# A change to a kernel

A Trainium2 kernel in raw Bass. Each change is traced through the code before it is run; then its result is given, and at the end why.

## The inputs

From the reference program:

~~~python
kernel_name = 'mk_gnn_resnorm_d4_gnn_r32_0ce99b'
~~~

The reference program's inputs, by name, type and shape:

~~~text
x: float32 [3125, 128]
src: int32 [50000]
dst: int32 [50000]
edge_attr_128: float32 [50000, 128]
edge_attr_4: float32 [50000, 4]
edge_attr_8: float32 [50000, 8]
edge_type_32: int32 [50000]
node_type_16: int32 [3125]
L0_gnn_Wk: float32 [2, 16, 128, 128]
L0_gnn_Wq: float32 [2, 16, 128, 128]
L0_gnn_Wv: float32 [2, 16, 128, 128]
L0_gnn_Wa: float32 [2, 16, 128, 128]
L0_gnn_Watt: float32 [2, 8, 32, 16, 16]
L0_gnn_Wmsg: float32 [2, 8, 32, 16, 16]
L0_gnn_pri: float32 [2, 8, 32]
L0_gnn_skip: float32 [2, 16]
L0_gnn_ln_g: float32 [2, 128]
L0_gnn_ln_b: float32 [2, 128]
L0_gnn_ff_w: float32 [128, 128]
L0_gnn_ff_b: float32 [128]
L1_gnn_We: float32 [128, 128]
L1_gnn_be: float32 [128]
L1_gnn_W1: float32 [256, 128]
L1_gnn_b1: float32 [128]
L1_gnn_W2: float32 [128, 128]
L1_gnn_b2: float32 [128]
L2_gnn_W_up_s: float32 [32, 32]
L2_gnn_W_up_v: float32 [32, 32]
L2_gnn_A1: float32 [8, 64]
L2_gnn_b1: float32 [64]
L2_gnn_A2: float32 [64, 64]
L2_gnn_b2: float32 [64]
L2_gnn_A3: float32 [64, 128]
L2_gnn_W_out_s: float32 [64, 32]
L2_gnn_W_out_v: float32 [64, 32]
L3_gnn_W1: float32 [128, 128]
L3_gnn_b1: float32 [128]
L3_gnn_g1: float32 [128]
L3_gnn_bt1: float32 [128]
L3_gnn_W2: float32 [128, 128]
L3_gnn_b2: float32 [128]
L3_gnn_g2: float32 [128]
L3_gnn_bt2: float32 [128]
~~~

## The kernel

This version passes the check below. Parts that the changes do not touch are left out, as marked.

~~~python
from contextlib import ExitStack
import concourse.bass as bass
import concourse.mybir as mybir
F32, I32, BF16, U8 = mybir.dt.float32, mybir.dt.int32, mybir.dt.bfloat16, mybir.dt.uint8
ALU = mybir.AluOpType
ACT = mybir.ActivationFunctionType
AX = mybir.AxisListType
P = 128
N, E = 3125, 50000
NT = -(-N // P)
NP = NT * P
W = 512
J = W // P
G = 98
EP = G * W
CH = 400
NC = NP // CH
TILES = EP // P
NTYPES, RELS, HEADS, HS, LAYERS = 16, 32, 8, 16, 2
BIG = 1.0e30
FAR = 1.0e6
class Stage:
# ... lines 23 to 26 left out
    def sb(self, name, shape, dt=F32):
        return self.stack.enter_context(self.nc.sbuf_tensor(f"{self.tag}_{name}", shape, dt))
    def ps(self, name, shape=(P, W)):
        return self.stack.enter_context(self.nc.psum_tensor(f"{self.tag}_{name}", list(shape), F32))
    def sem(self, name):
        s = self.nc.alloc_semaphore(f"{self.tag}_{name}")
        self.sems.append(s)
        return s
    def block(self):
        return self.stack.enter_context(self.nc.Block())
# ... lines 37 to 44 left out
def groups(eng, step, tail=None):
    for g in range(6):
        step(g // 4, g % 4)
    turns = (G - 2) // 4
    with eng.Fori(1, turns if tail is None else turns - 1) as q:
        step(q, 2)
        step(q, 3)
        step(q + 1, 0)
# ... lines 53 to 61 stand in the diff
        done[0] += 1
        ins.then_inc(sem, 1)
        eng.wait_ge(sem, done[0])
    return link
def constants(nc, K):
    with Stage(nc, "cst") as s:
        made = s.sem("made")
# ... lines 69 to 72 left out
        block = s.block()
        @block.gpsimd
        def _(pool):
            link = linked(pool, made)
            link(nc.gpsimd.memset(K.ident[:, :], 0.0))
            link(nc.gpsimd.affine_select(out=K.ident[:, :], in_=K.ident[:, :], compare_op=ALU.not_equal,
# ... lines 79 to 99 left out
def graph_index(nc, K, D):
    C = EP // P
    with Stage(nc, "idx") as s:
        loaded, made, coarse_in, fetched, back = (s.sem(x) for x in ("loaded", "made", "coarse", "fetched", "back"))
# ... lines 104 to 110 left out
        bias = s.sb("bias", [P, C], BF16)
# ... lines 112 to 123 left out
        block = s.block()
# ... lines 125 to 146 left out
        def _(pool):
            nc.gpsimd.iota(node_i[:, :], pattern=[[P, NT]], base=0, channel_multiplier=1).then_inc(fetched, 1)
            pool.wait_ge(made, 12)
            for k in range(2):
                for t in range(NT):
                    nc.gpsimd.indirect_dma_start(
                        fine[:, k, t, :], None, D.dst.rearrange("(t c) -> t c", c=P),
                        bass.IndirectOffsetOnAxis(ap=tile_i[:, k, t:t + 1], axis=0)).then_inc(fine_in, 16)
# ... lines 155 to 186 left out
def clear_edge_rows(nc, D):
    per = EP // P // 8
    with Stage(nc, "clr") as s:
        zeroed, stored = s.sem("zeroed"), s.sem("stored")
        zero = s.sb("zero", [P, per * P])
        block = s.block()
        @block.vector
        def _(dve):
            nc.vector.memset(zero[:, :], 0.0).then_inc(zeroed, 1)
        @block.sync
        def _(sp):
            sp.wait_ge(zeroed, 1)
            q = D.query_rows.rearrange("(p c) d -> p (c d)", p=P)
            for k in range(8):
                sp.dma_start(q[:, k * per * P:(k + 1) * per * P], zero[:, :]).then_inc(stored, 16)
            sp.wait_ge(stored, 8 * 16)
def to_rows(nc, K, tag, x, rows=None, dram=None, width=P, col=0, start=None, limit=None):
    with Stage(nc, tag) as s:
        turned, copied, stored = s.sem("turned"), s.sem("copied"), s.sem("stored")
        rows = rows or s.sb("rows", [P, NT, P])
        bank = [s.ps(f"bank{i}") for i in range(2)]
        n = -(-NT // J)
        block = s.block()
        @block.tensor
        def _(pe):
            for k in range(n):
                if k >= 2:
                    pe.wait_ge(copied, k - 1)
                for t in range(k * J, min(NT, k * J + J)):
                    last = nc.tensor.transpose(bank[k % 2][:, (t - k * J) * P:(t - k * J + 1) * P],
                                               x[:, t * P:(t + 1) * P], K.ident[:, :])
                last.then_inc(turned, 1)
        @block.scalar
        def _(act):
            for k in range(n):
                m = min(NT, k * J + J) - k * J
                act.wait_ge(turned, k + 1)
                nc.scalar.activation(rows[:, k * J:k * J + m, :].rearrange("p t d -> p (t d)"),
                                     bank[k % 2][:, 0:m * P], ACT.Copy).then_inc(copied, 1)
        if dram is not None and start is None:
            @block.sync
            def _(sp):
                view = dram.rearrange("(t p) d -> p t d", p=P)
                for k in range(n):
                    m = min(NT, k * J + J) - k * J
                    sp.wait_ge(copied, k + 1)
                    sp.dma_start(view[:, k * J:k * J + m, col:col + P], rows[:, k * J:k * J + m, :]).then_inc(stored, 16)
                sp.wait_ge(stored, 16 * n)
        if start is not None:
            @block.gpsimd
            def _(pool):
                for t in range(NT):
                    if t % J == 0:
                        pool.wait_ge(copied, t // J + 1)
                    nc.gpsimd.indirect_dma_start(dram, bass.IndirectOffsetOnAxis(ap=start[:, t:t + 1], axis=0),
                                                 rows[:, t, :], None, bounds_check=limit,
                                                 oob_is_err=False).then_inc(stored, 16)
                pool.wait_ge(stored, 16 * NT)
def ends(nc, K, D, tag, out, per_head=False):
    src, width = (D.att_sums, P + HEADS) if per_head else (D.sums, P)
    with Stage(nc, tag) as s:
        fetched, ready, turned, copied, made = (s.sem(x) for x in ("fetched", "ready", "turned", "copied", "made"))
        rows = s.sb("rows", [P, NT, width])
# ... lines 250 to 253 left out
        block = s.block()
        @block.gpsimd
        def _(pool):
            for t in range(NT):
                nc.gpsimd.indirect_dma_start(rows[:, t, :], None, src,
                                             bass.IndirectOffsetOnAxis(ap=K.end[:, t:t + 1], axis=0)).then_inc(fetched, 16)
# ... lines 260 to 275 left out
        def _(pe):
            pe.wait_ge(ready, 1)
            for k in range(n):
                if k >= 2:
                    pe.wait_ge(copied, k - 1)
                for t in range(k * J, min(NT, k * J + J)):
                    last = nc.tensor.transpose(bank[k % 2][:, (t - k * J) * P:(t - k * J + 1) * P],
                                               scaled[:, t, :], K.ident[:, :])
                last.then_inc(turned, 1)
        @block.scalar
        def _(act):
            for k in range(n):
                m = min(NT, k * J + J) - k * J
                act.wait_ge(turned, k + 1)
                nc.scalar.activation(out[:, k * W:k * W + m * P], bank[k % 2][:, 0:m * P], ACT.Copy).then_inc(copied, 1)
def linear(nc, K, tag, out, terms, bias=None, func=ACT.Identity, row_term=None, prepare=None):
    with Stage(nc, tag) as s:
        loaded, summed, done = s.sem("loaded"), s.sem("summed"), s.sem("done")
# ... lines 294 to 300 left out
        block = s.block()
# ... lines 302 to 326 left out
        def _(act):
            if bias is not None:
                act.wait_ge(loaded, loads)
            for c in range(NC):
                act.wait_ge(summed, c + 1)
                nc.scalar.activation(out[:, c * CH:(c + 1) * CH], acc[c % 2][:, 0:CH], func,
                                     bias=b[:, 0:1] if bias is not None else 0.0).then_inc(done, 1)
def layernorm(nc, K, tag, x, out, gain=None, shift=None, add=None, mix=None):
    with Stage(nc, tag) as s:
        loaded, added, meaned, centred, squared, varied, rooted, inverted, scaled = (
            s.sem(x) for x in ("loaded", "added", "meaned", "centred", "squared", "varied", "rooted", "inverted", "scaled"))
# ... lines 338 to 347 left out
        block = s.block()
# ... lines 349 to 351 left out
        def _(sp):
            if affine:
                sp.dma_start(gb[:, 0:1], gain.rearrange("(p o) -> p o", o=1)).then_inc(loaded, 16)
                sp.dma_start(gb[:, 1:2], shift.rearrange("(p o) -> p o", o=1)).then_inc(loaded, 16)
# ... lines 356 to 421 left out
        loaded, masked, used, summed, copied = (s.sem(x) for x in ("loaded", "masked", "used", "summed", "copied"))
# ... lines 423 to 425 left out
        block = s.block()
        @block.sync
        def _(sp):
            for m in range(M):
                sp.dma_start(w[:, m, :, :], weights[m].rearrange("t d o -> d t o")).then_inc(loaded, 16)
# ... lines 431 to 456 left out
        def _(act):
            with act.Fori(0, NC) as c:
                act.wait_ge(used, (c + 1) * NTYPES)
                for m in range(M):
                    nc.scalar.activation(outs[m][:, bass.ds(c * CH, CH)], acc[m][:, 0:CH], ACT.Copy).then_inc(copied, 1)
def sum_edges(nc, K, D, tag, table=None, linear_in=None, radial=False):
    with Stage(nc, tag) as s:
        idx_in = [s.sem(f"idx_in{k}") for k in range(4)]
        msg_in = [s.sem(f"msg_in{k}") for k in range(4)]
        stored = [s.sem(f"stored{k}") for k in range(4)]
        began, turned, scanned, turned_back, copied = (s.sem(x) for x in ("began", "turned", "scanned", "turned_back", "copied"))
        idx = [s.sb(f"idx{k}", [P, J], I32) for k in range(4)]
        rows = [s.sb(f"rows{k}", [P, W]) for k in range(4)]
        run = [s.sb(f"run{u}", [P, W]) for u in range(2)]
# ... lines 471 to 474 left out
            loaded, zeroed, hid1, lit1, hid2, lit2 = (s.sem(x) for x in ("loaded", "zeroed", "hid1", "lit1", "hid2", "lit2"))
# ... lines 476 to 484 left out
        sums = D.sums.rearrange("(g j p) d -> g p j d", j=J, p=P)
        block = s.block()
        def store(sp, k, g):
            sp.wait_ge(copied, g + 1)
            sp.dma_start(sums[bass.ds(g, 1), :, :, :].rearrange("g p j d -> (g p) j d"), out[k][:, :, :]).then_inc(stored[k], 16)
# ... lines 490 to 527 left out
        if table is not None:
            @block.gpsimd
            def _(pool):
                def step(q, k):
# ... lines 532 to 541 left out
        def _(pe):
            def step(q, k):
                g = q * 4 + k
                u = k % 2
                if table is not None:
# ... lines 547 to 549 left out
                    for j in range(J):
                        last = nc.tensor.transpose(msg[u][:, j * P:(j + 1) * P], rows[k][:, j * P:(j + 1) * P], K.ident[:, :])
# ... lines 552 to 566 left out
            def turn_back(h, v, early):
                pe.wait_ge(scanned, h + 1)
                if not early:
                    pe.wait_ge(copied, h - 1)
                for j in range(J):
                    last = nc.tensor.transpose(back[v][:, j * P:(j + 1) * P], run[v][:, j * P:(j + 1) * P], K.ident[:, :])
                last.then_inc(turned_back, 1)
# ... lines 574 to 581 left out
        def _(dve):
            if radial:
                nc.vector.memset(a2[:, 64:P], 0.0).then_inc(zeroed, 1)
            def step(q, k):
# ... lines 586 to 602 left out
        def _(act):
            def step(q, k):
                g = q * 4 + k
                act.wait_ge(turned_back, g + 1)
                if not first(q, k, 4):
                    act.wait_ge(stored[k], q * 16)
                nc.scalar.activation(out[k][:, :, :].rearrange("p j d -> p (j d)"), back[k % 2][:, :], ACT.Copy).then_inc(copied, 1)
# ... lines 610 to 635 left out
def relation_table(nc, K, D, tag, layer, key, value):
    Q = 4
    with Stage(nc, tag) as s:
        loaded, zeroed, put, ready, product, evac_k, evac_v = (
            s.sem(x) for x in ("loaded", "zeroed", "put", "ready", "product", "evac_k", "evac_v"))
        node_in = s.sem("node_in")
        stored = [s.sem(f"stored{q}") for q in range(Q)]
# ... lines 643 to 649 left out
        block = s.block()
        @block.gpsimd
        def _(pool):
            nc.gpsimd.memset(wk[:, :, :], 0.0).then_inc(zeroed, 1)
            nc.gpsimd.memset(wv[:, :, :], 0.0).then_inc(zeroed, 1)
# ... lines 655 to 690 left out
        def _(act):
            def tile(t):
                if not isinstance(t, int):
                    act.wait_ge(product, t * 16)
                nc.scalar.activation(kv[:, 0, :], key[:, bass.ds(t * P, P)], ACT.Copy).then_inc(node_in, 1)
                nc.scalar.activation(kv[:, 1, :], value[:, bass.ds(t * P, P)], ACT.Copy).then_inc(node_in, 1)
                for c in range(8):
                    act.wait_ge(product, t * 16 + 2 * c + 2)
                    if not isinstance(t, int):
                        act.wait_ge(stored[c // 2], t * 16)
                    nc.scalar.activation(part[c // 2][:, (c % 2) * 4:(c % 2) * 4 + 4, P:2 * P],
                                         bank[(2 * c + 1) % 8][:, :].rearrange("p (r d) -> p r d", d=P), ACT.Copy).then_inc(evac_v, 1)
# ... lines 703 to 706 left out
        def _(pe):
            pe.wait_ge(ready, 1)
            def tile(t):
                pe.wait_ge(node_in, t * 2 + 2)
                for c in range(8):
                    for k, (w, evac) in enumerate(((wk, evac_k), (wv, evac_v))):
                        if not (isinstance(t, int) and c < 4):
# ... lines 714 to 719 left out
def attention(nc, K, D, tag):
    V = P + HEADS
    with Stage(nc, tag) as s:
        idx_in, rows_in, query_in, bias_in, stored = ([s.sem(f"{x}{k}") for k in range(4)] for x in
                                                      ("idx_in", "rows_in", "query_in", "bias_in", "stored"))
        q_turned, k_turned, v_turned, v_copied, spread, multiplied, shifted, largest, difference, relued, weighted = (
            s.sem(x) for x in ("q_turned", "k_turned", "v_turned", "v_copied", "spread", "multiplied", "shifted",
                               "largest", "difference", "relued", "weighted"))
        began = s.sem("began")
        before, messaged, summed, turned_back, copied = (s.sem(x) for x in ("before", "messaged", "summed", "turned_back", "copied"))
        idx = [s.sb(f"idx{k}", [P, J], I32) for k in range(4)]
        rows = [s.sb(f"rows{k}", [P, J, 2 * P]) for k in range(4)]
# ... lines 732 to 744 stand in the diff
        out = [s.sb(f"out{k}", [P, J, V]) for k in range(4)]
        pq, pk, pv, pshift, pback, pden = (s.ps(x) for x in ("pq", "pk", "pv", "pshift", "pback", "pden"))
        pdiff = [s.ps(f"pdiff{u}") for u in range(2)]
        rows_d = D.query_rows.rearrange("(g j p) d -> g p j d", j=J, p=P)
        sums = D.att_sums.rearrange("(g j p) d -> g p j d", j=J, p=P)
        kvrow = D.kvrow.rearrange("(g j p) -> g p j", j=J, p=P)
# ... lines 751 to 778 stand in the diff
                g = q * 4 + k
                pool.wait_ge(idx_in[k], q * 16 + 16)
                if not first(q, k, 4):
                    pool.wait_ge(v_turned, g - 3)
                pool.sem_inc(began, 1)
                for j in range(J):
                    nc.gpsimd.indirect_dma_start(rows[k][:, j, :], None, D.table,
                                                 bass.IndirectOffsetOnAxis(ap=idx[k][:, j:j + 1], axis=0)).then_inc(rows_in[k], 16)
# ... lines 787 to 793 stand in the diff
                    pe.wait_ge(spread, g)
                for j in range(J):
                    last = nc.tensor.transpose(pq[:, j * P:(j + 1) * P], query[k][:, j, :], K.ident[:, :])
# ... lines 797 to 813 stand in the diff
                for j in range(J):
                    nc.tensor.transpose(pback[:, j * P:(j + 1) * P], run[u][:, j * P:(j + 1) * P], K.ident[:, :])
# ... lines 816 to 860 stand in the diff
                if not first(q, k, 2):
                    dve.wait_ge(multiplied, g - 1)
                if not first(q, k, 1):
                    dve.wait_ge(spread, g)
# ... lines 865 to 924 stand in the diff
            s.sem(x) for x in ("loaded", "gated", "hot", "spread", "lit", "done", "mixed"))
        skip = s.sb("skip", [NTYPES, 1])
        gate = s.sb("gate", [NTYPES, 1])
        gates = s.sb("gates", [NTYPES, P])
        onehot = s.sb("onehot", [NTYPES, NP])
# ... lines 930 to 932 left out
        block = s.block()
        @block.sync
        def _(sp):
            sp.dma_start(skip[:, :], D.L0_gnn_skip[layer, :].rearrange("(p o) -> p o", o=1)).then_inc(loaded, 16)
        @block.tensor
        def _(pe):
            pe.wait_ge(hot, 2)
            for c in range(NC):
                if c >= 2:
                    pe.wait_ge(mixed, 2 * (c - 1))
                nc.tensor.matmul(alpha[c % 2][:, 0:CH], gates[:, :], onehot[:, c * CH:(c + 1) * CH], start=True, stop=True).then_inc(spread_, 1)
        @block.scalar
        def _(act):
            act.wait_ge(loaded, 16)
            nc.scalar.activation(gate[:, :], skip[:, :], ACT.Sigmoid).then_inc(gated, 1)
            for c in range(NC):
                if c >= 2:
                    act.wait_ge(mixed, 2 * (c - 1))
                nc.scalar.activation(lifted[:, c % 2, :], new[:, c * CH:(c + 1) * CH], ACT.Silu).then_inc(lit, 1)
        @block.vector
        def _(dve):
            dve.wait_ge(gated, 1)
            nc.vector.tensor_copy(gates[:, :], gate[:, :].broadcast_to([NTYPES, P])).then_inc(hot, 1)
            nc.vector.tensor_scalar(onehot[:, :], K.ntype[0:NTYPES, :], K.pid[0:NTYPES, 0:1], None, ALU.is_equal).then_inc(hot, 1)
            for c in range(NC):
# ... lines 958 to 961 left out
                nc.vector.tensor_tensor(diff[:, c % 2, :], lifted[:, c % 2, :], old[:, part], ALU.subtract).then_inc(mixed, 1)
                dve.wait_ge(spread_, c + 1)
                dve.wait_ge(mixed, 2 * c + 1)
                nc.vector.tensor_tensor(diff[:, c % 2, :], diff[:, c % 2, :], alpha[c % 2][:, 0:CH], ALU.mult).then_inc(mixed, 1)
# ... lines 966 to 969 left out
        block = s.block()
        @block.vector
        def _(dve):
            nc.vector.tensor_tensor(out[:, :], a[:, :], b[:, :], op or ALU.add)
def degree_scale(nc, K, D):
    with Stage(nc, "deg") as s:
        loaded, made, rooted = s.sem("loaded"), s.sem("made"), s.sem("rooted")
        deg = s.sb("deg", [P, NP])
        block = s.block()
        @block.sync
        def _(sp):
            sp.dma_start(deg[:, :], D.degree.partition_broadcast(P)).then_inc(loaded, 16)
        @block.scalar
        def _(act):
            act.wait_ge(loaded, 16)
            nc.scalar.activation(deg[:, :], deg[:, :], ACT.Sqrt, bias=K.ones[:, 0:1]).then_inc(rooted, 1)
        @block.vector
        def _(dve):
            dve.wait_ge(rooted, 1)
            nc.vector.reciprocal(K.isd[:, :], deg[:, :]).then_inc(made, 1)
def batch_norm(nc, K, D, tag, sums, own, bias, gain, shift, out, relu):
    with Stage(nc, tag) as s:
        loaded, made, squared, rooted = (s.sem(x) for x in ("loaded", "made", "squared", "rooted"))
# ... lines 993 to 996 left out
        block = s.block()
        @block.sync
        def _(sp):
            for i, v in enumerate((bias, gain, shift)):
                sp.dma_start(cols[:, i:i + 1], v.rearrange("(p o) -> p o", o=1)).then_inc(loaded, 16)
# ... lines 1002 to 1019 left out
        def _(act):
            act.wait_ge(made, 8)
            nc.scalar.activation(st[:, 2:3], st[:, 1:2], ACT.Sqrt, scale=1.0 / N, bias=K.eps[:, 0:1]).then_inc(rooted, 1)
# ... lines 1023 to 1025 left out
        zeroed, loaded, made = s.sem("zeroed"), s.sem("loaded"), s.sem("made")
        tmp = [s.sb(f"tmp{i}", [P, 32]) for i in range(2)]
        block = s.block()
        @block.gpsimd
        def _(pool):
            for m in (up, *down, *tmp):
                nc.gpsimd.memset(m[:, :], 0.0).then_inc(zeroed, 1)
# ... lines 1033 to 1054 left out
def messages(nc, K, D, tag, down):
    with Stage(nc, tag) as s:
        idx_in, rows_in, edge_in, hidden_in, out_y_in, stored = ([s.sem(f"{x}{k}") for k in range(4)] for x in
                                                                 ("idx_in", "rows_in", "edge_in", "hidden_in", "out_y_in", "stored"))
        began, loaded, ones_set, scaled, turned, upcopied, radial, multiplied, mapped, graded, added, scanned, turned_back, copied = (
# ... lines 1060 to 1063 left out
        rows = [s.sb(f"rows{k}", [P, J, P]) for k in range(4)]
# ... lines 1065 to 1069 left out
        prod = [s.sb(f"prod{k}", [P, W]) for k in range(2)]
        vec = s.sb("vec", [P, W])
        total = s.sb("total", [P, W])
        run = [s.sb(f"run{u}", [P, W]) for u in range(2)]
# ... lines 1074 to 1078 left out
        sums = D.sums.rearrange("(g j p) d -> g p j d", j=J, p=P)
        block = s.block()
        @block.sync
        def _(sp):
# ... lines 1083 to 1085 left out
            def store(k, g):
                sp.wait_ge(copied, g + 1)
                sp.dma_start(sums[bass.ds(g, 1), :, :, :].rearrange("g p j d -> (g p) j d"), out[k][:, :, :]).then_inc(stored[k], 16)
            def step(q, k):
                g = q * 4 + k
                at = sp.snap(g * W) if not isinstance(g, int) else g * W
# ... lines 1092 to 1109 left out
            for k in range(4):
                sp.wait_ge(stored[k], 16 * len(range(k, G, 4)))
        @block.gpsimd
        def _(pool):
            for k in range(4):
                nc.gpsimd.memset(out_y[k][0:32, :], 1.0).then_inc(ones_set, 1)
            def step(q, k):
# ... lines 1117 to 1121 left out
                for j in range(J):
                    nc.gpsimd.indirect_dma_start(rows[k][:, j, :], None, D.rows,
                                                 bass.IndirectOffsetOnAxis(ap=idx[k][:, j:j + 1], axis=0)).then_inc(rows_in[k], 16)
            groups(pool, step)
        @block.tensor
        def _(pe):
            def turn(q, k):
                g = q * 4 + k
                u = k % 2
                for n in range(2):
# ... lines 1132 to 1134 left out
                    for j in range(J):
                        last = nc.tensor.transpose(pu[n][:, j * P:(j + 1) * P], sc[u][n][:, j, :], K.ident[:, :])
                    last.then_inc(turned, 1)
            def weigh(q, k):
                g = q * 4 + k
                pe.wait_ge(hidden_in[k], q * 16 + 16)
                for n in range(2):
                    if not first(q, k, 1):
                        pe.wait_ge(multiplied, 2 * g + n - 1)
                    nc.tensor.matmul(pr[n][:, :], a3[n][:, :], hidden[k][:, :], start=True, stop=True).then_inc(radial, 1)
            def turn_back(u, g, early):
                pe.wait_ge(scanned, g + 1)
                if not early:
                    pe.wait_ge(copied, g)
# ... lines 1149 to 1162 stand in the diff
                turn_back(k % 2, g, first(q, k, 1))
            pe.wait_ge(loaded, 16 * 8)
            turn(0, 0)
            turn(0, 1)
            weigh(0, 0)
            groups(pe, step, tail=step)
        @block.scalar
        def _(act):
            def copy_up(q, k):
                g = q * 4 + k
                for n in range(2):
                    act.wait_ge(turned, 2 * g + n + 1)
                    if not first(q, k, 2):
                        act.wait_ge(multiplied, 2 * (g - 1) + n - 1)
                    nc.scalar.activation(un[k % 2][n][:, :], pu[n][:, :], ACT.Copy).then_inc(upcopied, 1)
            def copy_out(k, h, uses):
                act.wait_ge(turned_back, h + 1)
# ... lines 1180 to 1186 stand in the diff
                copy_out(k, g, q)
            copy_up(0, 0)
            copy_up(0, 1)
            groups(act, step, tail=step)
        @block.vector
        def _(dve):
            def scale(q, k):
# ... lines 1194 to 1199 left out
                nc.vector.tensor_tensor(sc[u][0][:, :, :], rows[k][:, :, :],
                                        edge[k][:, :, 0:1].broadcast_to([P, J, P]), ALU.mult).then_inc(scaled, 1)
                nc.vector.tensor_tensor(sc[u][1][:, :, :].rearrange("p j (b c) -> p j b c", c=32),
                                        rows[k][:, :, :].rearrange("p j (b c) -> p j b c", c=32),
                                        edge[k][:, :, 1:5].unsqueeze(3).broadcast_to([P, J, 4, 32]), ALU.mult).then_inc(scaled, 1)
            def finish(q, k, u, g, early):
# ... lines 1206 to 1209 left out
                nc.vector.tensor_tensor(vec[:, :], pm[1][:, :], out_y[k][:, :], ALU.mult).then_inc(graded, 1)
# ... lines 1211 to 1213 left out
                nc.vector.tensor_tensor(total[:, :], pm[0][:, :], vec[:, :], ALU.add).then_inc(added, 1)
                dve.wait_ge(added, g + 1)
                if not (isinstance(g, int) and g < 2):
                    dve.wait_ge(turned_back, g - 1)
                nc.vector.tensor_tensor_scan(run[u][:, :], K.same[:, bass.ds(g * W, W)], total[:, :],
                                             0.0 if early else run[1 - u][:, W - 1:W], ALU.mult, ALU.add).then_inc(scanned, 1)
            def step(q, k, last_group=False):
                g = q * 4 + k
                u = k % 2
                for n in range(2):
# ... lines 1224 to 1227 left out
                    nc.vector.tensor_tensor(prod[n][:, :], pr[n][:, :], un[u][n][:, :], ALU.mult).then_inc(multiplied, 1)
# ... lines 1229 to 1236 left out
def build(nc, D, out):
    def dram(name, shape, dt=F32):
        return nc.dram_tensor(name, shape, dt).ap()
    D.coarse = dram("coarse", (TILES,), I32)
    D.same = dram("same", (EP,), U8)
    D.start_bias = dram("start_bias", (EP,), BF16)
    D.kvrow = dram("kvrow", (EP,), I32)
    D.degree = dram("degree", (NP,))
    D.query_rows = dram("query_rows", (EP, P))
    D.table = dram("table", (NP * RELS, 2 * P))
    D.att_sums = dram("att_sums", (EP, P + HEADS))
    D.sums = dram("sums", (EP, P))
    D.rows = dram("rows", (NP, P))
    D.hidden = dram("hidden", (64, EP))
    K = Names()
    with ExitStack() as stack:
        def sb(name, shape, dt=F32, st=stack):
            return st.enter_context(nc.sbuf_tensor(name, shape, dt))
        K.ident, K.negid, K.mean, K.headsum = (sb(x, [P, P]) for x in ("ident", "negid", "meanm", "headsum"))
# ... lines 1256 to 1262 stand in the diff
        clear_edge_rows(nc, D)
        a, b, c = (sb(x, [P, NP]) for x in ("a", "b", "c"))
        with ExitStack() as inner:
            h = sb("h", [P, NP], st=inner)
            K.ntype = sb("ntype", [P, NP], st=inner)
            load_nodes(nc, K, D, h)
            for l in range(LAYERS):
                typed_linear(nc, K, f"qkv{l}", h, [D.L0_gnn_Wq[l], D.L0_gnn_Wk[l], D.L0_gnn_Wv[l]], [a, b, c])
                to_rows(nc, K, f"qr{l}", a, dram=D.query_rows, start=K.start, limit=EP - 1)
                relation_table(nc, K, D, f"tab{l}", l, b, c)
                attention(nc, K, D, f"att{l}")
                ends(nc, K, D, f"agg{l}", a, per_head=True)
                typed_linear(nc, K, f"wa{l}", a, [D.L0_gnn_Wa[l]], [b])
# ... lines 1276 to 1281 stand in the diff
        linear(nc, K, "emb", b, [(D.L1_gnn_We, a)], row_term=(D.L1_gnn_be, D.degree))
        linear(nc, K, "w1", a, [(D.L1_gnn_W1[0:P, :], K.x), (D.L1_gnn_W1[P:2 * P, :], b)])
        to_rows(nc, K, "yr", a, dram=D.rows)
        sum_edges(nc, K, D, "nb", table=D.rows)
# ... lines 1286 to 1289 left out
        layernorm(nc, K, "norm1", K.x, K.x, add=a)
        with ExitStack() as inner:
            up = sb("up", [P, P], st=inner)
            down = [sb(f"down{k}", [P, P], st=inner) for k in range(2)]
            message_weights(nc, K, D, up, down)
            linear(nc, K, "upl", a, [(up, K.x)])
            to_rows(nc, K, "ur", a, dram=D.rows)
            messages(nc, K, D, "msg", down)
        ends(nc, K, D, "mse", a)
        layernorm(nc, K, "norm2", K.x, K.x, add=a)
        K.isd = sb("isd", [P, NP])
        degree_scale(nc, K, D)
        source = K.x
        for l in range(2):
            w, bias, gain, shift = D.l3[l]
            linear(nc, K, f"gcn{l}", a, [(w, source)])
            add_nodes(nc, f"gs{l}", b, a, K.isd, ALU.mult)
            to_rows(nc, K, f"gr{l}", b, dram=D.rows)
            sum_edges(nc, K, D, f"gsum{l}", table=D.rows)
            ends(nc, K, D, f"ge{l}", a)
            batch_norm(nc, K, D, f"bn{l}", a, b, bias, gain, shift, c, relu=l == 0)
            source = c
        layernorm(nc, K, "norm3", K.x, K.x, add=c)
# ... lines 1313 to 1331 stand in the diff
        b = s.sb("b", [P, 1])
        block = s.block()
        @block.sync
        def _(sp):
            sp.dma_start(b[:, :], bias.rearrange("(p o) -> p o", o=1)).then_inc(loaded, 16)
        @block.vector
        def _(dve):
            dve.wait_ge(loaded, 16)
            nc.vector.tensor_scalar(x[:, :], x[:, :], b[:, 0:1], 0.0, ALU.add, ALU.max).then_inc(done, 1)
def store_nodes(nc, K, out):
    with Stage(nc, "sto") as s:
        rows = s.sb("rows", [P, NT, P])
        to_rows(nc, K, "outr", K.x, rows=rows)
        stored = s.sem("stored")
        block = s.block()
        full = N // P
        @block.sync
        def _(sp):
            sp.dma_start(out[0:full * P, :].rearrange("(t p) d -> p t d", p=P), rows[:, 0:full, :]).then_inc(stored, 16)
            sp.dma_start(out[full * P:N, :], rows[0:N - full * P, full, :]).then_inc(stored, 16)
            sp.wait_ge(stored, 32)
# ... lines 1353 to 1380 left out
    D = Names()
    for name, a in arrays.items():
        ap = nc.dram_tensor(f"in_{name}", a.shape, mybir.dt.from_np(a.dtype), kind="ExternalInput").ap()
        D.__dict__[name] = ap
    D.l3 = [(D.L3_gnn_W1, D.L3_gnn_b1, D.L3_gnn_g1, D.L3_gnn_bt1), (D.L3_gnn_W2, D.L3_gnn_b2, D.L3_gnn_g2, D.L3_gnn_bt2)]
# ... lines 1386 to 1389 left out
~~~

## The check

Each version is built for the chip and then run in the instruction-level simulator with its race detector on. The run must end, and the outputs must be finite and agree with the reference within bounds. A version can fail by a data race, a semaphore race, a deadlock, NaN or inf, wrong values, a read of memory that it has not written, or a refusal by the build. The simulator fills memory that was never written with NaN and refuses most reads of bytes that still belong to an earlier tile.

## Change 1, to the kernel above

~~~diff
--- before.py
+++ after.py
@@ -53,9 +53,11 @@
         step(q + 1, 1)
     if tail is not None:
         for g in range(G - 4, G):
-            tail(g // 4, g % 4, g == G - 1)
+            tail(g // 4, g % 4, G - 1 - g)
 def first(q, k, n):
     return isinstance(q, int) and 4 * q + k < n
+def at(q, k, d):
+    return q + (k + d) // 4, (k + d) % 4
 def linked(eng, sem):
     done = [0]
     def link(ins):
@@ -732,13 +734,13 @@
         query = [s.sb(f"query{k}", [P, J, P]) for k in range(4)]
         bias = [s.sb(f"bias{k}", [P, W], BF16) for k in range(4)]
         qx = [s.sb(f"qx{u}", [P, W]) for u in range(2)]
-        prod = [s.sb(f"prod{u}", [P, W + 1]) for u in range(2)]
+        prod = [s.sb(f"prod{k}", [P, W + 1]) for k in range(4)]
         b = [s.sb(f"b{u}", [P, W]) for u in range(2)]
         up = s.sb("up", [P, W])
         down = s.sb("down", [P, W])
         decay = [s.sb(f"decay{u}", [P, W]) for u in range(2)]
         weight = [s.sb(f"weight{u}", [P, W]) for u in range(2)]
-        value = [s.sb(f"value{u}", [P, W]) for u in range(2)]
+        value = [s.sb(f"value{k}", [P, W]) for k in range(4)]
         message = s.sb("message", [P, W])
         run = [s.sb(f"run{u}", [P, W]) for u in range(2)]
         den = [s.sb(f"den{u}", [P, W]) for u in range(2)]
@@ -751,28 +753,26 @@
         block = s.block()
         @block.sync
         def _(sp):
-            def store(k, g):
-                sp.wait_ge(copied, 2 * (g + 1))
-                sp.dma_start(sums[bass.ds(g, 1), :, :, :].rearrange("g p j d -> (g p) j d"), out[k][:, :, :]).then_inc(stored[k], 16)
+            def marks(q, k):
+                g = q * 4 + k
+                here = sp.snap(g * W) if not isinstance(g, int) else g * W
+                if not first(q, k, 4):
+                    sp.wait_ge(largest, g - 3)
+                sp.dma_start(bias[k][:, :], D.start_bias[bass.ds(here, W)].partition_broadcast(P)).then_inc(bias_in[k], 16)
             def step(q, k):
                 g = q * 4 + k
-                at = sp.snap(g * W) if not isinstance(g, int) else g * W
                 if not first(q, k, 4):
                     sp.wait_ge(rows_in[k], q * 64)
                 with nc.allow_non_contiguous_dma(reason="one index per partition and tile"):
                     sp.dma_start(idx[k][:, :], kvrow[bass.ds(g, 1), :, :].rearrange("g p j -> (g p) j")).then_inc(idx_in[k], 16)
                 if not first(q, k, 4):
                     sp.wait_ge(q_turned, g - 3)
-                    sp.wait_ge(largest, g - 3)
                 sp.dma_start(query[k][:, :, :], rows_d[bass.ds(g, 1), :, :, :].rearrange("g p j d -> (g p) j d")).then_inc(query_in[k], 16)
-                sp.dma_start(bias[k][:, :], D.start_bias[bass.ds(at, W)].partition_broadcast(P)).then_inc(bias_in[k], 16)
-                if not first(q, k, 5):
-                    store((k + 3) % 4, g - 5)
+                if not first(q, k, 2):
+                    marks(*at(q, k, -2))
             groups(sp, step)
-            for g in range(G - 5, G):
-                store(g % 4, g)
-            for k in range(4):
-                sp.wait_ge(stored[k], 16 * len(range(k, G, 4)))
+            for g in (G - 2, G - 1):
+                marks(g // 4, g % 4)
         @block.gpsimd
         def _(pool):
             def step(q, k):
@@ -787,7 +787,7 @@
             groups(pool, step)
         @block.tensor
         def _(pe):
-            def turn_pair(q, k):
+            def turn_in(q, k):
                 g = q * 4 + k
                 pe.wait_ge(query_in[k], q * 16 + 16)
                 if not first(q, k, 1):
@@ -797,17 +797,23 @@
                 last.then_inc(q_turned, 1)
                 pe.wait_ge(rows_in[k], q * 64 + 64)
                 if not first(q, k, 1):
+                    pe.wait_ge(v_copied, g)
+                for j in range(J):
+                    last = nc.tensor.transpose(pv[:, j * P:(j + 1) * P], rows[k][:, j, P:2 * P], K.ident[:, :])
+                last.then_inc(v_turned, 1)
+                if not first(q, k, 1):
                     pe.wait_ge(multiplied, g)
                 for j in range(J):
                     last = nc.tensor.transpose(pk[:, j * P:(j + 1) * P], rows[k][:, j, 0:P], K.ident[:, :])
                 last.then_inc(k_turned, 1)
-            def turn_value(q, k):
-                if not first(q, k, 1):
-                    pe.wait_ge(v_copied, q * 4 + k)
-                for j in range(J):
-                    last = nc.tensor.transpose(pv[:, j * P:(j + 1) * P], rows[k][:, j, P:2 * P], K.ident[:, :])
-                last.then_inc(v_turned, 1)
-            def turn_back(u, h, early):
+            def subtract(k, h, early):
+                if not early:
+                    pe.wait_ge(relued, 2 * (h - 1))
+                nc.tensor.matmul(pdiff[k % 2][:, :], K.headsum[:, :], prod[k][:, 1:W + 1], start=True, stop=False)
+                pe.wait_ge(largest, h + 1)
+                nc.tensor.matmul(pdiff[k % 2][:, :], K.negid[:, :], b[k % 2][:, :], start=False, stop=True).then_inc(difference, 1)
+            def turn_back(k, h, early):
+                u = k % 2
                 pe.wait_ge(summed, 2 * (h + 1))
                 if not early:
                     pe.wait_ge(copied, 2 * h)
@@ -816,45 +822,27 @@
                 for j in range(J):
                     last = nc.tensor.transpose(pden[:, j * P:(j + 1) * P], den[u][:, j * P:(j + 1) * P], K.ident[:, :])
                 last.then_inc(turned_back, 1)
-            def step(q, k, last_group=False):
-                g = q * 4 + k
-                u = k % 2
+            def step(q, k, left=G):
+                g = q * 4 + k
                 pe.wait_ge(multiplied, g + 1)
                 if not first(q, k, 1):
                     pe.wait_ge(largest, g)
-                nc.tensor.matmul(pshift[:, :], K.headsum[:, :], prod[u][:, 0:W], start=True, stop=True).then_inc(shifted, 1)
-                if not last_group:
-                    turn_pair(q + k // 3, (k + 1) % 4)
-                if not first(q, k, 2):
-                    turn_back(u, g - 2, first(q, k, 3))
-                if not first(q, k, 2):
-                    pe.wait_ge(relued, 2 * (g - 1))
-                nc.tensor.matmul(pdiff[u][:, :], K.headsum[:, :], prod[u][:, 1:W + 1], start=True, stop=False)
-                pe.wait_ge(largest, g + 1)
-                nc.tensor.matmul(pdiff[u][:, :], K.negid[:, :], b[u][:, :], start=False, stop=True).then_inc(difference, 1)
-                if not last_group:
-                    turn_value(q + k // 3, (k + 1) % 4)
-            turn_pair(0, 0)
-            turn_value(0, 0)
+                nc.tensor.matmul(pshift[:, :], K.headsum[:, :], prod[k][:, 0:W], start=True, stop=True).then_inc(shifted, 1)
+                if not first(q, k, 1):
+                    subtract(at(q, k, -1)[1], g - 1, first(q, k, 3))
+                if left >= 2:
+                    turn_in(*at(q, k, 2))
+                if not first(q, k, 3):
+                    turn_back(at(q, k, -3)[1], g - 3, first(q, k, 4))
+            turn_in(0, 0)
+            turn_in(0, 1)
             groups(pe, step, tail=step)
-            turn_back(0, G - 2, False)
-            turn_back(1, G - 1, False)
-        @block.vector
-        def _(dve):
-            def accumulate(u, h, early1, early2):
-                dve.wait_ge(weighted, 2 * (h + 1))
-                dve.wait_ge(v_copied, h + 1)
-                if not early1:
-                    dve.wait_ge(summed, 2 * h)
-                nc.vector.tensor_tensor(message[:, :], value[u][:, :], weight[u][:, :], ALU.mult).then_inc(messaged, 1)
-                dve.wait_ge(messaged, h + 1)
-                if not early2:
-                    dve.wait_ge(turned_back, h - 1)
-                nc.vector.tensor_tensor_scan(run[u][:, :], decay[u][:, :], message[:, :],
-                                             0.0 if early1 else run[1 - u][:, W - 1:W], ALU.mult, ALU.add).then_inc(summed, 1)
-                nc.vector.tensor_tensor_scan(den[u][:, :], decay[u][:, :], weight[u][:, :],
-                                             0.0 if early1 else den[1 - u][:, W - 1:W], ALU.mult, ALU.add).then_inc(summed, 1)
-            def step(q, k):
+            subtract((G - 1) % 4, G - 1, False)
+            for h in range(G - 3, G):
+                turn_back(h % 4, h, False)
+        @block.vector
+        def _(dve):
+            def multiply(q, k):
                 g = q * 4 + k
                 u = k % 2
                 dve.wait_ge(q_turned, g + 1)
@@ -865,60 +853,96 @@
                 nc.vector.tensor_tensor_scan(qx[u][:, :], K.same[:, bass.ds(g * W, W)], pq[:, :],
                                              0.0 if first(q, k, 1) else qx[1 - u][:, W - 1:W],
                                              ALU.mult, ALU.add).then_inc(spread, 1)
-                if not first(q, k, 2):
-                    dve.wait_ge(difference, g - 1)
+                if not first(q, k, 4):
+                    dve.wait_ge(difference, g - 3)
                 if first(q, k, 1):
-                    nc.vector.memset(prod[u][:, 0:1], 0.0).then_inc(before, 1)
+                    nc.vector.memset(prod[k][:, 0:1], 0.0).then_inc(before, 1)
                 else:
                     dve.wait_ge(multiplied, g)
-                    nc.vector.tensor_copy(prod[u][:, 0:1], prod[1 - u][:, W:W + 1]).then_inc(before, 1)
+                    nc.vector.tensor_copy(prod[k][:, 0:1], prod[(k + 3) % 4][:, W:W + 1]).then_inc(before, 1)
                 dve.wait_ge(k_turned, g + 1)
                 dve.wait_ge(spread, g + 1)
                 dve.wait_ge(before, g + 1)
-                nc.vector.tensor_tensor(prod[u][:, 1:W + 1], qx[u][:, :], pk[:, :], ALU.mult).then_inc(multiplied, 1)
+                nc.vector.tensor_tensor(prod[k][:, 1:W + 1], qx[u][:, :], pk[:, :], ALU.mult).then_inc(multiplied, 1)
+            def accumulate(k, h, early1, early2):
+                u = k % 2
+                dve.wait_ge(weighted, 2 * (h + 1))
+                dve.wait_ge(v_copied, h + 1)
+                if not early1:
+                    dve.wait_ge(summed, 2 * h)
+                nc.vector.tensor_tensor(message[:, :], value[k][:, :], weight[u][:, :], ALU.mult).then_inc(messaged, 1)
+                if not early2:
+                    dve.wait_ge(turned_back, h - 1)
+                nc.vector.tensor_tensor_scan(den[u][:, :], decay[u][:, :], weight[u][:, :],
+                                             0.0 if early1 else den[1 - u][:, W - 1:W], ALU.mult, ALU.add).then_inc(summed, 1)
+                dve.wait_ge(messaged, h + 1)
+                nc.vector.tensor_tensor_scan(run[u][:, :], decay[u][:, :], message[:, :],
+                                             0.0 if early1 else run[1 - u][:, W - 1:W], ALU.mult, ALU.add).then_inc(summed, 1)
+            def step(q, k, left=G):
+                g = q * 4 + k
+                u = k % 2
+                if left:
+                    multiply(*at(q, k, 1))
                 if not first(q, k, 2):
-                    accumulate(u, g - 2, first(q, k, 3), first(q, k, 4))
+                    accumulate(at(q, k, -2)[1], g - 2, first(q, k, 3), first(q, k, 4))
                 dve.wait_ge(shifted, g + 1)
+                if not first(q, k, 2):
+                    dve.wait_ge(difference, g - 1)
                 if not first(q, k, 1):
                     dve.wait_ge(largest, g)
                 dve.wait_ge(bias_in[k], q * 16 + 16)
                 nc.vector.tensor_tensor_scan(b[u][:, :], pshift[:, :], bias[k][:, :],
                                              0.0 if first(q, k, 1) else b[1 - u][:, W - 1:W],
                                              ALU.max, ALU.add).then_inc(largest, 1)
-            groups(dve, step)
-            accumulate(0, G - 2, False, False)
-            accumulate(1, G - 1, False, False)
+            multiply(0, 0)
+            groups(dve, step, tail=step)
+            accumulate((G - 2) % 4, G - 2, False, False)
+            accumulate((G - 1) % 4, G - 1, False, False)
         @block.scalar
         def _(act):
-            def copy_out(k, h, uses):
+            def copy_value(q, k):
+                g = q * 4 + k
+                act.wait_ge(v_turned, g + 1)
+                if not first(q, k, 4):
+                    act.wait_ge(messaged, g - 3)
+                nc.scalar.activation(value[k][:, :], pv[:, :], ACT.Copy).then_inc(v_copied, 1)
+            def weigh(k, h, early, second):
+                u = k % 2
+                act.wait_ge(difference, h + 1)
+                if not early:
+                    act.wait_ge(weighted, 2 * h)
+                nc.scalar.activation(up[:, :], pdiff[u][:, :], ACT.Relu).then_inc(relued, 1)
+                nc.scalar.activation(down[:, :], pdiff[u][:, :], ACT.Relu, scale=-1.0).then_inc(relued, 1)
+                if not second:
+                    act.wait_ge(summed, 2 * (h - 1))
+                act.wait_ge(relued, 2 * h + 1)
+                nc.scalar.activation(decay[u][:, :], up[:, :], ACT.Exp, scale=-1.0).then_inc(weighted, 1)
+                act.wait_ge(relued, 2 * h + 2)
+                nc.scalar.activation(weight[u][:, :], down[:, :], ACT.Exp, scale=-1.0).then_inc(weighted, 1)
+            def put_out(q, k, h):
                 act.wait_ge(turned_back, h + 1)
-                if not (isinstance(uses, int) and uses == 0):
-                    act.wait_ge(stored[k], uses * 16)
+                if not (isinstance(q, int) and q == 0):
+                    act.wait_ge(stored[k], q * 16)
                 nc.scalar.activation(out[k][:, :, 0:P], pback[:, :].rearrange("p (j d) -> p j d", j=J), ACT.Copy).then_inc(copied, 1)
                 nc.scalar.activation(out[k][:, :, P:V], pden[:, 0:J * P:HS].rearrange("p (j d) -> p j d", j=J), ACT.Copy).then_inc(copied, 1)
-            def step(q, k):
-                g = q * 4 + k
-                u = k % 2
-                act.wait_ge(v_turned, g + 1)
-                if not first(q, k, 2):
-                    act.wait_ge(messaged, g - 1)
-                nc.scalar.activation(value[u][:, :], pv[:, :], ACT.Copy).then_inc(v_copied, 1)
-                act.wait_ge(difference, g + 1)
+                act.wait_ge(copied, 2 * (h + 1))
+                act.dma_start(sums[bass.ds(h, 1), :, :, :].rearrange("g p j d -> (g p) j d"), out[k][:, :, :]).then_inc(stored[k], 16)
+            def step(q, k, left=G):
+                g = q * 4 + k
                 if not first(q, k, 1):
-                    act.wait_ge(weighted, 2 * g)
-                nc.scalar.activation(up[:, :], pdiff[u][:, :], ACT.Relu).then_inc(relued, 1)
-                nc.scalar.activation(down[:, :], pdiff[u][:, :], ACT.Relu, scale=-1.0).then_inc(relued, 1)
-                if not first(q, k, 2):
-                    act.wait_ge(summed, 2 * (g - 1))
-                act.wait_ge(relued, 2 * g + 1)
-                nc.scalar.activation(decay[u][:, :], up[:, :], ACT.Exp, scale=-1.0).then_inc(weighted, 1)
-                act.wait_ge(relued, 2 * g + 2)
-                nc.scalar.activation(weight[u][:, :], down[:, :], ACT.Exp, scale=-1.0).then_inc(weighted, 1)
-                if not first(q, k, 2):
-                    copy_out((k + 2) % 4, g - 2, q if k >= 2 else q - 1)
-            groups(act, step)
-            for g in range(G - 2, G):
-                copy_out(g % 4, g, g // 4)
+                    weigh(at(q, k, -1)[1], g - 1, first(q, k, 2), first(q, k, 3))
+                if left >= 2:
+                    copy_value(*at(q, k, 2))
+                if not first(q, k, 3):
+                    put_out(*at(q, k, -3), g - 3)
+            copy_value(0, 0)
+            copy_value(0, 1)
+            groups(act, step, tail=step)
+            weigh((G - 1) % 4, G - 1, False, False)
+            for h in range(G - 3, G):
+                put_out(h // 4, h % 4, h)
+            for k in range(4):
+                act.wait_ge(stored[k], 16 * len(range(k, G, 4)))
 def mix_with_input(nc, K, D, tag, layer, new, old, out):
     with Stage(nc, tag) as s:
         loaded, gated, hot, spread_, lit, done, mixed = (
@@ -1149,14 +1173,14 @@
                 for j in range(J):
                     last = nc.tensor.transpose(pback[:, j * P:(j + 1) * P], run[u][:, j * P:(j + 1) * P], K.ident[:, :])
                 last.then_inc(turned_back, 1)
-            def step(q, k, last=False):
+            def step(q, k, left=G):
                 g = q * 4 + k
                 for n, free in enumerate((added, graded)):
                     pe.wait_ge(multiplied, 2 * g + n + 1)
                     if not first(q, k, 1):
                         pe.wait_ge(free, g)
                     nc.tensor.matmul(pm[n][:, :], down[n][:, :], prod[n][:, :], start=True, stop=True).then_inc(mapped, 1)
-                if not last:
+                if left:
                     weigh(q + k // 3, (k + 1) % 4)
                 if not (isinstance(g, int) and g >= G - 2):
                     turn(q + k // 2, (k + 2) % 4)
@@ -1180,7 +1204,7 @@
                 if not (isinstance(uses, int) and uses == 0):
                     act.wait_ge(stored[k], uses * 16)
                 nc.scalar.activation(out[k][:, :, :].rearrange("p j d -> p (j d)"), pback[:, :], ACT.Copy).then_inc(copied, 1)
-            def step(q, k, last=False):
+            def step(q, k, left=G):
                 g = q * 4 + k
                 if not (isinstance(g, int) and g >= G - 2):
                     copy_up(q + k // 2, (k + 2) % 4)
@@ -1256,7 +1280,6 @@
         K.eps, K.ones, K.pid = sb("eps", [P, 1]), sb("ones", [P, 1]), sb("pid", [P, 1])
         K.end, K.start = sb("end", [P, NT], I32), sb("start", [P, NT], I32)
         K.degree, K.has = sb("degree_sb", [P, NT]), sb("has", [P, NT])
-        K.x = sb("x", [P, NP])
         constants(nc, K)
         K.same = sb("same_sb", [P, EP], U8)
         graph_index(nc, K, D)
@@ -1276,6 +1299,8 @@
                 mix_with_input(nc, K, D, f"mix{l}", l, b, h, c)
                 layernorm(nc, K, f"ln{l}", c, h, D.L0_gnn_ln_g[l], D.L0_gnn_ln_b[l])
             linear(nc, K, "ff", a, [(D.L0_gnn_ff_w, h)], D.L0_gnn_ff_b)
+        K.x = sb("x", [P, NP])
+        load_input(nc, K, D)
         layernorm(nc, K, "norm0", K.x, K.x, add=a)
         sum_edges(nc, K, D, "ea", linear_in=D.ea128, radial=True)
         ends(nc, K, D, "eae", a)
@@ -1313,19 +1338,26 @@
         store_nodes(nc, K, out)
 def load_nodes(nc, K, D, h):
     with Stage(nc, "ldn") as s:
-        loaded, cast = s.sem("loaded"), s.sem("cast")
+        loaded, h_loaded, cast = s.sem("loaded"), s.sem("h_loaded"), s.sem("cast")
         nt = s.sb("nt", [P, NP], I32)
         block = s.block()
         @block.sync
         def _(sp):
             sp.dma_start(nt[:, :], D.ntype.partition_broadcast(P)).then_inc(loaded, 16)
+            sp.dma_start(h[:, :], D.x).then_inc(h_loaded, 16)
+            sp.wait_ge(h_loaded, 16)
+        @block.vector
+        def _(dve):
+            dve.wait_ge(loaded, 16)
+            nc.vector.tensor_copy(K.ntype[:, :], nt[:, :]).then_inc(cast, 1)
+def load_input(nc, K, D):
+    with Stage(nc, "ldx") as s:
+        loaded = s.sem("loaded")
+        block = s.block()
+        @block.sync
+        def _(sp):
             sp.dma_start(K.x[:, :], D.x).then_inc(loaded, 16)
-            sp.dma_start(h[:, :], D.x).then_inc(loaded, 16)
-            sp.wait_ge(loaded, 48)
-        @block.vector
-        def _(dve):
-            dve.wait_ge(loaded, 48)
-            nc.vector.tensor_copy(K.ntype[:, :], nt[:, :]).then_inc(cast, 1)
+            sp.wait_ge(loaded, 16)
 def relu_bias(nc, K, tag, x, bias):
     with Stage(nc, tag) as s:
         loaded, done = s.sem("loaded"), s.sem("done")
~~~

### Trace

1. Hunks in order.
 - `groups`: the tail's third argument becomes `G - 1 - g`, so g = 94..97 get 3, 2, 1, 0. `at(q, k, d)` is new.
 - attention buffers: `prod` and `value` go from two slots to four.
 - attention sync: bias loads move to `marks`, two groups late. Output stores leave this queue.
 - attention PE: `turn_in` puts the pv transposes before the pk ones and runs two groups ahead; `subtract` lags by one, `turn_back` by three.
 - attention DVE: `multiply` runs one group ahead; `accumulate` does den before run.
 - attention ACT: `copy_value` is two ahead, `weigh` one behind, `put_out` three behind, with the store on ACT's queue.
 - messages: PE and ACT steps take `left`.
 - build and load_nodes: `K.x` is allocated after the inner stack closes and is filled by `load_input`.

2. Loop coverage. With a tail, `turns - 1 = 23`, so `Fori(1, 23)` gives q = 1..22 and groups 6..93; the tail gives 94..97. `at(q, 0, -3)` is (q-1, 1) and `at(q, 3, 2)` is (q+1, 1), both right. `if left >= 2` stops `turn_in` and `copy_value` at group 97 (from g = 95); `if left` stops `multiply` at 97 (from g = 96). Counts agree.

3. Does the start deadlock? PE runs `turn_in(0)`, then `turn_in(1)`, which needs spread 1, v_copied 1 and multiplied 1; DVE's `multiply(0, 0)` and ACT's `copy_value(0, 0)` give them. PE step 0 shifts group 0, then `turn_in(2)` needs multiplied 2, from DVE step 0's `multiply(1)`, which needs only k_turned 2. PE step 1 needs largest 1, which DVE's scan in step 0 gives after shifted 1. Progress holds.

4. Middle trip, g = 10. DVE: `multiply(11)` needs k_turned 12 (PE step 9) and difference 8 (`subtract(7)`, PE step 8). `accumulate(8)` needs weighted 18 from ACT step 9, which needs difference 9 from PE step 9, and turned_back 7, which is `turn_back(6)` in PE step 9. PE step 9's `turn_in(11)` needs multiplied 11, from DVE step 9, and v_copied 11, from ACT step 8. ACT `put_out(7)` needs turned_back 8, PE step 10. No cycle appears. At the end `subtract(97)` waits largest 98, `turn_back(95..97)` and `put_out(95..97)` pair off.

5. Four-slot buffers. `prod[k]` for g is written after `dve.wait_ge(difference, g - 3)`, so `subtract(g-4)` has finished; its shift matmul came earlier on PE, where matmuls complete in program order. The column copied from `prod[(k + 3) % 4]` is group g-1's, covered by `multiplied >= g`. `value[k]` waits `messaged, g - 3`, the product of g-4 that read it. Both close.

6. Two-slot and single buffers. `b[u]` now waits `difference, g - 1`, so `subtract(g-2)` has read it. `pdiff` waits `relued, 2 * (h - 1)`, both Relus of h-2. `decay` and `weight` wait `summed, 2 * (h - 1)`, both scans of h-2, whatever their order. `run` and `den` wait `turned_back, h - 1`; the initial columns are covered by `summed, 2 * h`, as is the reuse of `message`. These waits stand.

7. `bias[k]` is reloaded after `largest, g - 3`, the scan of g-4. Group g's bias is issued in SP step g+2, which waits q_turned g-1; no dependence on group g's own scan. `out[k]`: `put_out` waits `stored[k], q * 16` with the shifted q, so for h = 7 it asks 16, the store of group 3. The store follows `copied, 2 * (h + 1)`, and ACT waits for all stores at the end. Closed.

8. Who frees `rows[k]`? The gather's step is unchanged: `pool.wait_ge(idx_in[k], q * 16 + 16)`, then `pool.wait_ge(v_turned, g - 3)`, then four `indirect_dma_start(rows[k][:, j, :], ...)` which write all 2 * P columns. Before the change `turn_pair` transposed `rows[k][:, j, 0:P]` into pk first and `turn_value` came later, so v_turned stood for both reads.
 In `turn_in` the order is now pv transposes, `last.then_inc(v_turned, 1)`, `pe.wait_ge(multiplied, g)`, then the pk transposes that read `rows[k][:, j, 0:P]`, then k_turned. v_turned reaching g-3 therefore says that pv of group g-4 is done; pk of g-4 comes later.

9. Numbers: g = 5, k = 1. Pool waits `v_turned >= 2`. That increment comes in `turn_in(0, 1)` after the pv transposes; PE then waits `multiplied >= 1`, which DVE may not have given yet. Pool may at once gather group 5 into `rows[1]` while pk of group 1 has still to read it. In a middle trip, g = 50, the pair is pv(46) and pk(46), with pk held behind multiplied 46.

10. Could another chain order the pair? The idx load for g in SP step g comes after `rows_in[k] >= q*64` (a gather completion), after step g-1's `q_turned >= g-4` (pq of group g-5), and after `marks(g-3)` with `largest >= g-6`. None reaches pk of g-4. `began` is incremented by Pool, so it orders nothing behind PE. `k_turned` is waited on only by DVE, and Pool waits on no DVE semaphore here. The pair write-by-DMA against read-by-TensorE is unordered. The Trainium skill's architecture page says that engines run in parallel and synchronise only through semaphores, so no implicit order fills the gap.

11. How likely is it to be met? Pool prefetches with four slots and tends to sit at this very wait; its gather is released by the increment that precedes pk. A detector that looks for an ordering chain finds none from group 4 on; the data overwritten would be the key half of group g-4.

12. Remaining places. `query[k]` waits `q_turned, g - 3`, which is its only reader. `pk` waits `multiplied, g`, `pv` waits `v_copied, g`, `pq` waits `spread, g`. `K.x` is written by `load_input` before `norm0`, and SP waits for it before the block ends; the printed lines before that read `h`, not `K.x`. `h` is awaited by SP on its own semaphore; `nt` by DVE with `loaded, 16`. In messages, PE's `if left` keeps the old meaning. DVE's `step(q, k, last_group=False)` there is unchanged and its uses are left out, so whether it receives 3, 2, 1, 0 cannot be told; it comes after attention anyway.

13. Weighing. Deadlock, PSUM reuse and the rotated buffers close. The moved v_turned increment no longer covers the key transposes, so the gather into `rows[k]` races with TensorE's read in the first attention layer. A data race is the forecast, met before the messages stage could fail.

Verdict before the run: it fails with a data race (chance of passing: 4 in 100).

### Result

The version failed with a data race.

~~~text
RaceCondition: Single-core race (core 0)
WRITE(att0_rows0) without proper synchronization with prior op READ(att0_rows0) which is PE instruction #818, but this WRITE is only synchronized with PE instructions through #817. The current op is SDMA packets on SWDGE queue 0 (qPoolDynamic) engines 0,1,2,3,4,5,6,7,8,9,10,11,12,13,14,15 (#91 on engine 0).
Prior Instruction I-1614 :  PE Matmult out=[dt.float32@att0_pk_set:[[512, 128], [1, 128]]] in=[dt.float32@ident_set:[[128, 128], [1, 128]], dt.float32@att0_rows0_set:[[1024, 128], [1, 128]]] start_tensor_calc=True stop_tensor_calc=True is_transpose=True tile_size=(128, 128) tile_position=(0, 0) 
Current Instruction I-1490 :  PL DMACopy out=[dt.float32@att0_rows0_set:[[1024, 128], [1, 256]]] in=[dt.float32@table_set:[[256, 102400], [1, 256]], dt.int32@att0_idx0_set:[[4, 128], [1, 1]], R[Pool_last_index_1488]] queue=qPoolDynamic mode=Copy oob_is_err=True cce_op=AluOpType.bypass single_packet=False ant_dge_precooked=False  update:S[att0_rows_in0]+=16
~~~

## Trying a fix

Step 8 found it. PE #818 reads `att0_rows0` into `att0_pk`; the gather I-1490 overwrites slot 0 while ordered only through #817, where `v_turned` stands. Pool must wait `k_turned`, now last. Separately, `messages` still declares `last_group`, likely inverted by the tail's new count.

~~~diff
--- before.py
+++ after.py
@@ -780,5 +780,5 @@
                 pool.wait_ge(idx_in[k], q * 16 + 16)
                 if not first(q, k, 4):
-                    pool.wait_ge(v_turned, g - 3)
+                    pool.wait_ge(k_turned, g - 3)
                 pool.sem_inc(began, 1)
                 for j in range(J):
@@ -1242,5 +1242,6 @@
                 nc.vector.tensor_tensor_scan(run[u][:, :], K.same[:, bass.ds(g * W, W)], total[:, :],
                                              0.0 if early else run[1 - u][:, W - 1:W], ALU.mult, ALU.add).then_inc(scanned, 1)
-            def step(q, k, last_group=False):
+            def step(q, k, left=G):
+                last_group = not left
                 g = q * 4 + k
                 u = k % 2
~~~

`k_turned >= g - 3` follows both transposes of group g-4, so the slot is free. The wait adds no cycle: group g-4's keys need only `multiplied` up to g-4, and the gather is first used in `turn_in` of g. The `messages` edit restores the old flag: false by default and true at group 97 alone. Remaining risk lies in left-out lines and in the ACT store queue; buffers and counts otherwise close. Chance of passing: 86 in 100.

The patched version passed the check.

The run confirms that waiting on `k_turned` removes the race and that no other fault shows; the patched version was not run on a chip. The wait cures the fault at the last reader of `rows[k]` and gives up only a gather that starts before the keys are read. By the code, moving the key transposes first in `turn_in` would also do (not run). The try's "need only `multiplied` up to g-4" is too short: before the keys of group g-4, `turn_in` also waits for `query_in`, `spread`, `rows_in` and `v_copied`. None of these counts needs the gather of group g, so there is still no cycle. The `last_group` edit guesses at left-out lines; no run tested it alone, so neither its need nor its effect is proven.

## Why change 1 failed

The rule comes from the code: the semaphore that frees `rows[k]` must be raised after the last read of it. Before the change `turn_pair` read the keys first and `turn_value` raised `v_turned` after the values, so one count covered both reads.

A chip could be harmed too: from group 1 on, pk also waits for `multiplied`, so a gather can replace keys not yet read, and the architecture page says that engines synchronize only through semaphores (not run).

The trace in hindsight. The forecast was right. Steps 8 to 10 decided it. Step 9's example of group 5 is sound; the reported pair sits in slot 0 instead, which step 11's "from group 4 on" covers. One slip: step 3 says `multiply(1)` "needs only k_turned 2", but the code also waits `q_turned`, `spread` and `before` at 2; PE raises q_turned 2 earlier in the same `turn_in`, and DVE raises the other two itself, so the conclusion stands. Step 12 left open the `last_group` of the messages stage, and it stays open: the patched version passed with the old flag restored, which does not show that the flag was used.

To carry over. When a change swaps two reads of one buffer on the reading engine, find every wait that frees the buffer by the semaphore of one of the reads, and check that its increment still follows the last read, or that another chain of waits orders the overwrite after that read.
